# A change to a kernel

A Trainium2 kernel in Tile for eight cores. Each change is traced through the code before it is run; then its result is given, and at the end why.

## The inputs

From the reference program:

~~~python
kernel_name = 'mk_adj_ffn_d1_adj_r2_bdda69'
~~~

The reference program's inputs, by name, type and shape, before any split over the cores:

~~~text
x: bfloat16 [8192, 128]
adj: bfloat16 [8192, 8192]
L0_gnn_gcn_w: bfloat16 [128, 128]
L0_gnn_gcn_b: bfloat16 [128]
L0_gnn_ln_g: bfloat16 [128]
L0_gnn_ln_b: bfloat16 [128]
L0_gnn_w_in: bfloat16 [128, 512]
L0_gnn_conv_w: bfloat16 [256, 4]
L0_gnn_conv_b: bfloat16 [256]
L0_gnn_w_xp: bfloat16 [256, 40]
L0_gnn_w_dt: bfloat16 [8, 256]
L0_gnn_b_dt: bfloat16 [256]
L0_gnn_A_log: bfloat16 [256, 16]
L0_gnn_D_skip: bfloat16 [256]
L0_gnn_w_out: bfloat16 [256, 128]
L0_ffn_W_ih: bfloat16 [512, 128]
L0_ffn_W_hh: bfloat16 [512, 128]
L0_ffn_b_ih: bfloat16 [512]
L0_ffn_b_hh: bfloat16 [512]
L0_ffn_W_lin: bfloat16 [2, 128]
L0_ffn_b_lin: bfloat16 [2]
L0_ffn_fw_att: bfloat16 [1, 128]
L0_ffn_bw_att: bfloat16 [1, 128]
~~~

## The kernel

This version passes the check below. Parts that the changes do not touch are left out, as marked.

~~~python
import numpy as np
import concourse.bass as bass
from concourse import masks, mybir
A = mybir.ActivationFunctionType
O = mybir.AluOpType
BF = mybir.dt.bfloat16
F32 = mybir.dt.float32
G8 = [list(range(8))]
P = 128
NSEG = 4
NITER = 6
LAG = 4
RATE = 2.25
LOAD_HOPS = 5
ADJ_BUFS = 5
GATES = (0, 3, 1, 2)
EXP_LN = "natural_log_exp_and_others"
def input_shard_spec():
    return {}
class Kernel:
    def __init__(self, tc, ins, outs):
        self.tc, self.nc, self.ins, self.out = tc, tc.nc, ins, outs[0]
    def load_x(self, wp):
        nc = self.nc
        self.xo = wp.tile([P, NSEG, 2, P], BF, name="xo")
        xv = self.ins["x"].rearrange("(s r j p) d -> s p r j d", s=NSEG, r=8, j=2)
        for s in range(NSEG):
            (nc.sync, nc.scalar)[s % 2].dma_start(
                out=self.xo[:, s],
                in_=xv[s][:, bass.ds(self.pid, 1)].rearrange("p r j d -> p (r j) d"),
            )
        self.ident = wp.tile([P, P], BF, name="ident")
        masks.make_identity(nc, self.ident[:])
        self.eps = wp.tile([P, 1], F32, name="eps")
        nc.gpsimd.memset(self.eps[:], 1e-5)
        nc.scalar.preload_act_table_set(EXP_LN)
        self.rows_in = wp.tile([16, P], BF, name="rows_in")
        nc.gpsimd.memset(self.rows_in[:], 0.0)
        self.ones_row = wp.tile([1, 512], BF, name="ones_row")
    def load_consts(self, wp):
        nc, ins = self.nc, self.ins
        g = lambda k: ins["L0_gnn_" + k]
        f = lambda k: ins["L0_ffn_" + k]
        def get(q, name, shape, src, dtype=BF):
            t = wp.tile(shape, dtype, name=name)
            q.dma_start(out=t[:] if len(src.shape) == len(shape) else t[:].rearrange("p a b -> p (a b)"), in_=src)
            return t
        sy, po = nc.sync, nc.gpsimd
        row = lambda ap: ap.unsqueeze(0)
        self.gcn_w = get(sy, "gcn_w", [P, P], g("gcn_w")[:, :])
        self.gcn_b = get(sy, "gcn_b", [1, P], row(g("gcn_b")[:]))
        po.memset(self.ones_row[:], 1.0)
        R = self.rows_in
        sy.dma_start(out=R[0:1], in_=row(g("ln_g")[:]))
        sy.dma_start(out=R[1:2], in_=row(g("ln_b")[:]))
        sy.dma_start(out=R[2:4], in_=g("D_skip").rearrange("(m p) -> m p", p=P))
        sy.dma_start(out=R[4:5], in_=f("fw_att")[:, :])
        sy.dma_start(out=R[5:6], in_=f("bw_att")[:, :])
        sy.dma_start(out=R[6:8], in_=f("W_lin")[:, :])
        flat = g("A_log").rearrange("c n -> (c n)")
        for m in range(2):
            sy.dma_start(
                out=R[8 + 2 * m : 10 + 2 * m],
                in_=flat[bass.ds(self.pid * 256 + m * 2048, 256)].rearrange("(h l) -> h l", h=2),
            )
        self.w_in = get(sy, "w_in", [P, 512], g("w_in")[:, :])
        self.cw = get(
            sy, "cw", [P, 256, 4], g("conv_w")[:, :].rearrange("c k -> (c k)").unsqueeze(0).to_broadcast([P, 1024])
        )
        self.w_xp = get(po, "w_xp", [P, 2, 40], g("w_xp").rearrange("(m p) k -> p m k", p=P))
        self.w_dt = get(po, "w_dt", [8, 256], g("w_dt")[:, :])
        self.conv_row = get(po, "conv_row", [1, 256], row(g("conv_b")[:]))
        self.dt_row = get(po, "dt_row", [1, 256], row(g("b_dt")[:]))
        oh = np.zeros((32, 4, 8, 16), np.float32)
        for t in range(4):
            for c in range(8):
                oh[8 * t + c, t, c, :] = 1.0
        tab = nc.inline_tensor(oh.reshape(32, 512), name="oh_tab")
        self.oh = get(po, "oh", [32, 4, P], tab[:, :])
        tab = nc.inline_tensor(
            np.ascontiguousarray(oh.reshape(32, 4, 128).transpose(2, 1, 0)).reshape(128, 128), name="ohT_tab"
        )
        self.ohT = get(po, "ohT", [P, 4, 32], tab[:, :])
        self.w_out = get(po, "w_out", [P, 2, P], g("w_out").rearrange("(m p) d -> p m d", p=P))
        self.wih = get(po, "wih", [P, 4, P], f("W_ih").rearrange("(g p) d -> p g d", p=P))
        self.whh = get(po, "whh", [P, 4, P], f("W_hh").rearrange("(g p) d -> p g d", p=P))
        self.lb2 = wp.tile([2, 512], BF, name="lb2")
        po.dma_start(out=self.lb2[0:1], in_=row(f("b_ih")[:]))
        po.dma_start(out=self.lb2[1:2], in_=row(f("b_hh")[:]))
        self.blin = get(po, "blin", [P, 2], row(f("b_lin")[:]).to_broadcast([P, 2]))
        n = np.arange(32)
        before = (n[None, None, :] < (np.arange(4)[None, :] * 8 + np.arange(8)[:, None])[:, :, None]).astype(np.float32)
        tab = nc.inline_tensor(before.reshape(8, 128), name="before_tab")
        self.before = get(po, "before", [P, 4, 32], tab[bass.ds(self.pid, 1), :].to_broadcast([P, P]), F32)
    def prep_vectors(self, wp, pp):
        nc = self.nc
        ps = pp.tile([P, 8, P], BF, name="tp")
        nc.tensor.transpose(ps[:, 0, 0:16], self.rows_in[:], self.ident[0:16, 0:16])
        self.vec = wp.tile([P, 16], F32, name="vec")
        nc.scalar.activation(self.vec[:], ps[:, 0, 0:16], A.Copy)
        place = dict(ln_g=(0, 1), ln_b=(1, 1), D=(2, 2), fw=(4, 1), bw=(5, 1), W0=(6, 1), W1=(7, 1), alog=(8, 4))
        self.v = {k: self.vec[:, a : a + w] for k, (a, w) in place.items()}
    def prep_weights(self, wp, pp):
        nc = self.nc
        w_xp = self.w_xp
        self.wk = wp.tile([P, 4, 256], BF, name="wk")
        nc.vector.tensor_mul(
            self.wk[:],
            self.w_in[:, 0:256].unsqueeze(1).to_broadcast([P, 4, 256]),
            self.cw[:].rearrange("p c k -> p k c"),
        )
        ps = pp.tile([P, 8, P], BF, name="tp")
        for m in range(2):
            nc.tensor.transpose(ps[0:8, m], w_xp[:, m, 0:8], self.ident[:])
        xpT = wp.tile([8, 2, P], BF, name="xpT")
        nc.vector.tensor_copy(xpT[:], ps[0:8, 0:2])
        self.wc = wp.tile([P, 2, 256], BF, name="wc")
        pw = pp.tile([P, 512], F32, name="misc", bufs=1)
        for m in range(2):
            nc.tensor.matmul(pw[:, m * 256 : m * 256 + 256], xpT[:, m], self.w_dt[:], start=True, stop=True)
        nc.vector.tensor_copy(self.wc[:].rearrange("p m c -> p (m c)"), pw[:])
        self.Aneg = wp.tile([P, 4], F32, name="Aneg")
        nc.scalar.activation(self.Aneg[:], self.v["alog"], A.Exp)
        nc.vector.tensor_scalar(self.Aneg[:], self.Aneg[:], -1.0, None, O.mult)
    def prep_lstm(self, wp, pp):
        nc = self.nc
        self.wihT = wp.tile([P, 4, P], BF, name="wihT")
        self.whhT = wp.tile([P, 4, P], BF, name="whhT")
        for src, dst in ((self.wih, self.wihT), (self.whh, self.whhT)):
            ps = pp.tile([P, 8, P], BF, name="tp")
            for k in range(4):
                nc.tensor.transpose(ps[:, k], src[:, GATES[k]], self.ident[:])
            nc.scalar.activation(dst[:], ps[:, 0:4], A.Copy)
        e = nc.gpsimd
        self.ones2 = wp.tile([2, 512], BF, name="ones2")
        e.memset(self.ones2[:], 1.0)
        self.thr = wp.tile([P, 1], F32, name="thr")
        e.tensor_sub(self.thr[:], self.blin[:, 0:1], self.blin[:, 1:2])
        self.fmb = wp.tile([P, 1], F32, name="fmb")
        e.tensor_sub(self.fmb[:], self.v["fw"], self.v["bw"])
        nfw = wp.tile([P, 1], F32, name="nfw")
        e.tensor_scalar(nfw[:], self.v["fw"], -1.0, None, O.mult)
        self.diag = {}
        for key, sc in (("2", 2.0), ("nfw", nfw[:]), ("fmb", self.fmb[:])):
            t = wp.tile([P, P], BF, name="diag" + key)
            e.tensor_scalar(t[:], self.ident[:], sc, None, O.mult)
            self.diag[key] = t
        self.W1c = wp.tile([P, P], BF, name="W1c")
        e.tensor_copy(self.W1c[:], self.v["W1"].to_broadcast([P, P]))
        self.W0c = wp.tile([P, P], BF, name="W0c")
        e.tensor_scalar(self.W0c[:], self.v["W0"].to_broadcast([P, P]), -1.0, None, O.mult)
    def rstd(self, out, var):
        nc = self.nc
        nc.scalar.activation(out, var, A.Ln, bias=self.eps[:])
        nc.scalar.activation(out, out, A.Exp, scale=-0.5)
    def norm_x(self, sp, dst):
        nc, tc = self.nc, self.tc
        mine = sp.tile([P, 8, P], BF, name="xn_mine", bufs=1)
        mv = sp.tile([P, 8, 2], F32, name="mv", bufs=1)
        rs = sp.tile([P, 8], F32, name="rs8", bufs=1)
        with tc.collective(replica_groups=G8, shared_outs=[dst[:]], sems=1) as cc:
            (r,) = cc.sems
            n = 0
            for h in range(2):
                sl = slice(4 * h, 4 * h + 4)
                for i in range(4 * h, 4 * h + 4):
                    st = sp.tile([P, 6], F32, name="st", bufs=4)
                    nc.vector.bn_stats(st[:], self.xo[:, i // 2, i % 2])
                    nc.vector.bn_aggr(mv[:, i], st[:])
                self.rstd(rs[:, sl], mv[:, sl, 1])
            for h in range(2):
                sl = slice(4 * h, 4 * h + 4)
                for i in range(4 * h, 4 * h + 4):
                    (nc.gpsimd if i % 4 == 3 else nc.vector).tensor_scalar(
                        mine[:, i], self.xo[:, i // 2, i % 2], mv[:, i, 0:1], rs[:, i : i + 1], O.subtract, O.mult
                    )
                n += cc.remote_dma_broadcast_einops(
                    dst[:, :, sl], mine[:, sl], remote_sem=r, repeat="R p i d -> S p R i d"
                )
            cc.wait_inc(r, n, acquire=[dst[:]])
    def load_adj(self, n):
        if n >= 32:
            return
        s, j, hf = n // 8, n // 4 % 2, n % 4
        av = self.ins["adj"].rearrange("(s r j p) k -> s j r p k", s=NSEG, r=8, j=2)
        raw = self.pools["adj"].tile([P, 16, P], BF, name="raw")
        self.nc.sync.dma_start(
            out=raw[:].rearrange("p t k -> p (t k)"),
            in_=av[s][j][bass.ds(self.pid, 1), :, hf * 2048 : hf * 2048 + 2048].rearrange("r p k -> (r p) k"),
        )
        self.raws[n] = raw
    def adj_stream(self):
        nc = self.nc
        pp = self.pools["psum"]
        aT = {}
        todo = []
        def mm(q):
            b, hf = q // 4, q % 4
            if hf == 0:
                self.agg[b] = pp.tile([P, P], F32, name="agg", bufs=1)
            for k in range(16):
                nc.tensor.matmul(
                    self.agg[b][:], self.xn[:, k // 2, hf * 2 + k % 2], aT[q][:, k],
                    start=hf + k == 0, stop=hf == 3 and k == 15,
                )
            del aT[q]
            if hf == 3:
                aggT = self.pools["work"].tile([P, P], BF, name="aggT")
                nc.scalar.activation(aggT[:], self.agg.pop(b)[:], A.Copy)
                self.chains.append(self.rows(b, aggT))
        for q in range(32):
            raw = self.raws.pop(q)
            aT[q] = self.pools["adjT"].tile([P, 16, P], BF, name="aT")
            for i in range(2):
                ps = pp.tile([P, 8, P], BF, name="tp")
                for k in range(8):
                    nc.tensor.transpose(ps[:, k], raw[:, i * 8 + k], self.ident[:])
                if (q * 2 + i) % self.split == self.split - 1:
                    nc.vector.tensor_copy(aT[q][:, i * 8 : i * 8 + 8], ps[:])
                else:
                    nc.scalar.activation(aT[q][:, i * 8 : i * 8 + 8], ps[:], A.Copy)
                if i == 1:
                    self.load_adj(q + ADJ_BUFS)
                    todo.append(q)
                if len(todo) > LAG:
                    mm(todo.pop(0))
                if todo and q >= 2 * LAG and len(todo) > 1:
                    mm(todo.pop(0))
                yield
        while todo:
            mm(todo.pop(0))
            yield
    def rows(self, b, aggT):
        nc = self.nc
        sp, pp = self.pools["work"], self.pools["psum"]
        s, j = b // 2, b % 2
        if j == 0:
            self.hT[s] = self.pools["seg"].tile([P, 4 + 256], BF, name="hT")
        hT = self.hT[s]
        yield
        yield from self.take("misc")
        hp = pp.tile([P, 512], F32, name="misc", bufs=1)
        nc.tensor.matmul(hp[:, 0:P], aggT[:], self.gcn_w[:], start=True, stop=False)
        nc.tensor.matmul(hp[:, 0:P], self.ones_row[:, 0:P], self.gcn_b[:], start=False, stop=True)
        hr = sp.tile([P, P], F32, name="hr")
        nc.scalar.activation(hr[:], hp[:, 0:P], A.Relu)
        self.locks.discard("misc")
        yield
        st = sp.tile([P, 6], F32, name="st", bufs=4)
        mv = sp.tile([P, 2], F32, name="mv1")
        nc.vector.bn_stats(st[:], hr[:])
        nc.vector.bn_aggr(mv[:], st[:])
        rs = sp.tile([P, 1], F32, name="rs1")
        self.rstd(rs[:], mv[:, 1:2])
        yield
        hn = sp.tile([P, P], BF, name="hn")
        nc.vector.tensor_scalar(hn[:], hr[:], mv[:, 0:1], rs[:], O.subtract, O.mult)
        yield
        ps = pp.tile([P, 8, P], BF, name="tp")
        nc.tensor.transpose(ps[:, 0], hn[:], self.ident[:])
        nc.vector.tensor_scalar(
            hT[:, 4 + j * P : 4 + j * P + P], ps[:, 0], self.v["ln_g"], self.v["ln_b"], O.mult, O.add
        )
        if j == 1:
            self.chains.append(self.front(s))
        yield
    def take(self, key):
        while key in self.locks:
            yield
        self.locks.add(key)
    def front(self, s):
        nc, tc = self.nc, self.tc
        sp, pp, seg = self.pools["work"], self.pools["psum"], self.pools["seg"]
        yield from self.take("front")
        hT = self.hT.pop(s)
        edge = seg.tile([P, 9, 4], BF, name="edge")
# ... lines 277 to 286 left out
        sz = seg.tile([P, 2, 256], BF, name="sz")
        u = sp.tile([P, 2, 256], BF, name="u")
        flat = lambda t: t[:].rearrange("p m t -> p (m t)")
        zp = pp.tile([P, 512], F32, name="fr")
# ... lines 291 to 301 left out
        xc = pp.tile([P, 512], F32, name="fr")
# ... lines 303 to 312 left out
        dp = pp.tile([P, 512], F32, name="fr")
# ... lines 314 to 318 left out
        bc = pp.tile([P, 512], F32, name="fr")
        for k in range(2):
            nc.tensor.matmul(bc[0:32, 0:256], self.w_xp[:, k, 8:40], u[:, k], start=k == 0, stop=k == 1)
        sf = sp.tile([P, 512], F32, name="sf", bufs=1)
        nc.vector.tensor_scalar(sf[:], dp[:], 30.0, None, O.min)
        bcs = sp.tile([32, 256], BF, name="bcs")
        nc.vector.tensor_copy(bcs[:], bc[0:32, 0:256])
        yield
        nc.scalar.activation(sf[:], sf[:], A.Exp)
        nc.scalar.activation(sf[:], sf[:], A.Ln, bias=1.0)
        yield
        dd = sp.tile([P, 2, 2, 256], BF, name="dd")
        half = lambda t: t[:].rearrange("p (m t) -> p m t", m=2)
        nc.vector.tensor_tensor(dd[:, :, 0], half(sf), half(dp), O.max)
        nc.vector.tensor_mul(dd[:, :, 1], dd[:, :, 0], u[:])
        uds = seg.tile([P, 2, 256], BF, name="uds")
        rx = self.pools["dram"].tile([32, 2, 8, 256], BF, name="rx")
        bca = self.pools["dram"].tile([32, 8, 256], BF, name="bca")
        with tc.collective(replica_groups=G8, shared_outs=[rx[:], bca[:]], sems=1) as cc:
            (sem,) = cc.sems
            n = 0
# ... lines 340 to 353 left out
        for _ in range(LOAD_HOPS):
            yield
        self.loaded.add(s)
    def load_scan(self, s):
        nc = self.nc
        rx, bca, _, _ = self.ready[s]
        sp = self.pools["scan"]
        T = 2048
        dt = sp.tile([32, T], BF, name="dt")
        nc.sync.dma_start(out=dt[:], in_=rx[:, 0].rearrange("c r t -> c (r t)"))
        rep = {}
        for key, lo in (("B", 0), ("C", 16)):
            rep[key] = sp.tile([P, T], BF, name=key + "rep")
            nc.sync.dma_start(
                out=rep[key][:],
                in_=bca[lo : lo + 16].rearrange("n r t -> n (r t)").unsqueeze(0).to_broadcast([8, 16, T]),
            )
            if key == "B":
                self.load_dtu(s, 0)
        self.reps[s] = (dt, rep)
    def load_dtu(self, s, t):
        rx = self.ready[s][0]
        dtu = self.pools["scan"].tile([P, 2048], BF, name="dtu")
        self.nc.sync.dma_start(
            out=dtu[:],
            in_=rx[8 * t : 8 * t + 8, 1].rearrange("c r t -> c (r t)").unsqueeze(1).to_broadcast([8, 16, 2048]),
        )
        self.dtus[s, t] = dtu
    def decays(self, s, t, half):
        nc = self.nc
        dt = self.reps[s][0]
        if half == 0:
            self.dAs[s, t] = self.pools["scan"].tile([P, 2048], F32, name="dA")
        dA = self.dAs[s, t]
        for c in range(2 * half, 2 * half + 2):
            ps = self.pools["psum"].tile([P, 512], F32, name="rep")
            nc.tensor.matmul(ps[:], self.oh[:, t], dt[:, c * 512 : c * 512 + 512], start=True, stop=True)
            nc.scalar.activation(dA[:, c * 512 : c * 512 + 512], ps[:], A.Exp, scale=self.Aneg[:, t : t + 1])
    def scan_step(self, s, t, c):
        nc = self.nc
        sp = self.pools["scan"]
        dA, dtu, rep = self.dAs[s, t], self.dtus[s, t], self.reps[s][1]
        if c == 0:
            self.h = sp.tile([P, 2048], BF, name="h")
            self.chs.setdefault(s, []).append(sp.tile([P, 2048], BF, name="hc", bufs=6))
        h, hc = self.h, self.chs[s][t]
        sl = slice(c * 1024, c * 1024 + 1024)
        nc.vector.tensor_mul(dtu[:, sl], dtu[:, sl], rep["B"][:, sl])
        init = h[:, 1023:1024] if c else (0.0 if s == 0 else self.state[:, t : t + 1])
        nc.vector.tensor_tensor_scan(h[:, sl], dA[:, sl], dtu[:, sl], init, O.mult, O.add)
        if c == 1 and s < NSEG - 1:
            nc.gpsimd.tensor_copy(self.state[:, t : t + 1], h[:, 2047:2048])
        nc.gpsimd.tensor_mul(hc[:, sl], h[:, sl], rep["C"][:, sl])
        ns, nt = (s, t + 1) if t < 3 else (s + 1, 0)
        if c == 0 and t < 3:
            self.load_dtu(s, t + 1)
        if ns in self.loaded and ((ns, nt) not in self.dAs or c == 1):
            for half in (range(2) if c == 1 and (ns, nt) not in self.dAs else (c,)):
                self.decays(ns, nt, half)
    def back(self, s):
        nc, tc = self.nc, self.tc
        sp, pp, seg = self.pools["work"], self.pools["psum"], self.pools["seg"]
        _, _, sz, uds = self.ready.pop(s)
# ... lines 417 to 419 left out
        yp = pp.tile([P, 512], F32, name="misc", bufs=1)
# ... lines 421 to 427 left out
        ys = sp.tile([P, 8, 2, 32], BF, name="ys")
        nc.scalar.activation(ys[:].rearrange("p r j c -> p (r j c)"), yp[:], A.Copy)
        self.locks.discard("misc")
        yT = sp.tile([P, 8, 2, 32], BF, name="yT")
# ... lines 432 to 441 left out
        tmp = sp.tile([P, 2, 2, P], BF, name="tmp", bufs=1)
# ... lines 443 to 449 left out
        ps = pp.tile([P, 8, P], BF, name="tp")
# ... lines 451 to 453 left out
        y2 = sp.tile([P, 2, 256], BF, name="y2")
        yv = ps[:, 0:4].rearrange("p (m j) t -> p m (j t)", m=2)
        nc.vector.tensor_mul(y2[:], yv, sz[:])
        nc.vector.tensor_add(y2[:], y2[:], uds[:])
        yield
        both = sp.tile([P, 2, 2, P], BF, name="both")
        yield from self.take("misc")
        x2 = pp.tile([P, 512], F32, name="misc", bufs=1)
        mv = sp.tile([P, 2, 2], F32, name="mv2")
        rs = sp.tile([P, 2], F32, name="rs2")
        for j in range(2):
# ... lines 465 to 468 left out
            st = sp.tile([P, 6], F32, name="st", bufs=4)
            nc.vector.bn_stats(st[:], xj)
            nc.vector.bn_aggr(mv[:, j], st[:])
        self.rstd(rs[:], mv[:, :, 1])
        yield
        nc.scalar.activation(both[:, 0], x2[:, 0:256].rearrange("p (j d) -> p j d", j=2), A.Copy)
        for j in range(2):
            nc.vector.tensor_scalar(
                both[:, 1, j], x2[:, j * P : j * P + P], mv[:, j, 0:1], rs[:, j : j + 1], O.subtract, O.mult
            )
        self.locks.discard("misc")
        yield
        ps = pp.tile([P, 8, P], BF, name="tp")
# ... lines 482 to 486 left out
        dst = self.x2all[:, :, s * 2048 : s * 2048 + 2048].rearrange("p v (r t) -> p v r t", r=8)
        with tc.collective(replica_groups=G8, shared_outs=[dst], sems=1) as cc:
            (sem,) = cc.sems
            n = cc.remote_dma_broadcast_einops(dst, snd, remote_sem=sem, repeat="R p v t -> S p v R t")
            cc.wait_inc(sem, n, acquire=[dst])
        yield
    def lstm(self, lp, pp):
        nc, tc = self.nc, self.tc
        G = pp.tile([P, 2, 4, 512], F32, name="G", bufs=1)
# ... lines 496 to 499 left out
        for it in range(NITER):
            E = lp.tile([P, 40, 2], F32, name="E", bufs=2)
            nc.gpsimd.memset(E[:, 0:1], 0.0)
            for hf in range(2):
# ... lines 504 to 515 left out
                io = lp.tile([P, 2, 512], BF, name="io")
                sf = lp.tile([P, 512], F32, name="sf")
                tg = lp.tile([P, 512], BF, name="tg")
# ... lines 519 to 522 left out
                c = lp.tile([P, 2, 256], F32, name="c")
# ... lines 524 to 527 left out
                th = lp.tile([P, 2, 256], BF, name="th")
                nc.scalar.activation(th[:], c[:], A.Tanh)
                H = lp.tile([P, 2, 256], BF, name="H%d" % hf)
                nc.vector.tensor_mul(H[:], th[:], two(io[:, 1]))
                D = lp.tile([P, 2, 257], BF, name="D%d" % hf)
# ... lines 533 to 538 left out
                snd = lp.tile([P, 2, 2], F32, name="snd%d" % hf)
# ... lines 540 to 542 left out
                with tc.collective(replica_groups=G8, shared_outs=[dst], sems=1) as cc:
                    (sem,) = cc.sems
                    n = cc.remote_dma_broadcast_einops(dst, snd[:], remote_sem=sem, repeat="R p s v -> S p s R v")
                    cc.wait_inc(sem, n, acquire=[dst])
                old = bnd[hf]
                bnd[hf] = lp.tile([P, 2, 2], F32, name="bnd%d" % hf)
# ... lines 549 to 558 left out
    def attention(self, lp, pp):
        nc, tc = self.nc, self.tc
        w = lp.tile([P, 4, 256], BF, name="w", bufs=1)
        inc = lp.tile([P, 4, 256], BF, name="inc", bufs=1)
        tot = lp.tile([P, 4], F32, name="tot", bufs=1)
        one = lp.tile([P, 256], BF, name="one", bufs=1)
        nc.gpsimd.memset(one[:], 1.0)
        for hf in range(2):
            H = self.H[hf]
            ps = pp.tile([P, 2, 256], F32, name="lg", bufs=2)
# ... lines 569 to 575 left out
        tots = lp.tile([P, 4, 8], F32, name="tots", bufs=1)
# ... lines 577 to 581 left out
        m8 = lp.tile([P, 4, 32], F32, name="m8", bufs=1)
        nc.vector.tensor_mul(m8[:], tv.unsqueeze(1).to_broadcast([P, 4, 32]), self.before[:])
        off = lp.tile([P, 4], F32, name="off", bufs=1)
        al = lp.tile([P, 1], F32, name="al", bufs=1)
# ... lines 586 to 589 left out
        cb = lp.tile([P, 4, P], BF, name="cb", bufs=1)
        nc.vector.tensor_copy(cb[:], off[:].unsqueeze(2).to_broadcast([P, 4, P]))
        po = pp.tile([P, 4, 2, P], F32, name="po", bufs=1)
        res = lp.tile([P, 4, 2, P], BF, name="res", bufs=1)
        for s in range(4):
            H = self.H[s // 2][:, s % 2]
# ... lines 596 to 608 left out
        fin = lp.tile([P, 4, 8, 2 * P], BF, name="fin", bufs=1)
# ... lines 610 to 619 left out
    def hop(self):
        for g in list(self.chains):
            if next(g, "end") == "end":
                self.chains.remove(g)
    def pipeline(self, wp, pp):
        adj = self.adj_stream()
        self.split = 2
        n = 0
        while 0 not in self.loaded:
            next(adj, None)
            if n == 5:
                self.prep_vectors(wp, pp)
            if n == 8:
                self.prep_weights(wp, pp)
            self.hop()
            n += 1
        self.split = 4
        self.decays(0, 0, 0)
        self.decays(0, 0, 1)
        credit = 0.0
        for s in range(NSEG):
            while s not in self.loaded:
                next(adj, None)
                self.hop()
            if (s, 0) not in self.dAs:
                self.decays(s, 0, 0)
                self.decays(s, 0, 1)
            for t in range(4):
                for c in range(2):
                    self.scan_step(s, t, c)
                    for _ in range(3):
                        self.hop()
                        credit += RATE / 3
                        if credit >= 1.0:
                            credit -= 1.0
                            next(adj, None)
            if s == 0:
                self.prep_lstm(wp, pp)
            self.chains.append(self.back(s))
        while self.chains:
            self.hop()
    def run(self):
        nc, tc = self.nc, self.tc
        self.pid = nc.partition_id()
        self.vpid = self.gpid = self.pid
        self.chains, self.locks, self.loaded, self.agg = [], set(), set(), {}
        self.raws, self.hT, self.ready, self.reps, self.dtus, self.dAs, self.chs = {}, {}, {}, {}, {}, {}, {}
        with tc.sbuf_pool(name="w", bufs=1) as wp, tc.tile_pool(name="keep", bufs=1, space=bass.MemoryType.DRAM) as kp:
            self.x2all = kp.tile([P, 2, 8192], BF, name="x2all")
            self.xT = wp.tile([P, NSEG, 2, 256], BF, name="xT")
            self.state = wp.tile([P, 4], F32, name="state")
            with (
                tc.sbuf_pool(name="xn", bufs=1) as xp,
                tc.sbuf_pool(name="adj", bufs=ADJ_BUFS) as ap,
                tc.sbuf_pool(name="adjT", bufs=6) as atp,
                tc.sbuf_pool(name="work", bufs=2) as sp,
                tc.sbuf_pool(name="seg", bufs=3) as seg,
                tc.sbuf_pool(name="scan", bufs=2) as scp,
                tc.tile_pool(name="dram", bufs=2, space=bass.MemoryType.DRAM) as dp,
                tc.psum_pool(name="ps", bufs=2) as pp,
                tc.manual_schedule(),
            ):
                self.pools = dict(adj=ap, adjT=atp, work=sp, seg=seg, scan=scp, dram=dp, psum=pp)
                self.xn = xp.tile([P, 8, 8, P], BF, name="xn")
                self.load_x(wp)
                for n in range(ADJ_BUFS):
                    self.load_adj(n)
                self.norm_x(sp, self.xn)
                self.load_consts(wp)
                self.pipeline(wp, pp)
            with tc.sbuf_pool(name="lstm", bufs=2) as lp:
                with tc.psum_pool(name="ps2", bufs=1) as pp, tc.manual_schedule():
                    self.lstm(lp, pp)
                with tc.psum_pool(name="ps3", bufs=1) as pp:
                    self.attention(lp, pp)
def kernel(tc, ins, outs):
    Kernel(tc, ins, outs).run()
~~~

## The check

Each version is built for the chip and then run in the instruction-level simulator with its race detector on. The run must end, and the outputs must be finite and agree with the reference within bounds. A version can fail by a data race, a semaphore race, a deadlock, NaN or inf, wrong values, a read of memory that it has not written, or a refusal by the build. The simulator fills memory that was never written with NaN and refuses most reads of bytes that still belong to an earlier tile. Tile gives a tile its slot at its first write; tiles of one tag take their slots in the order in which the code first writes them, while other ready work may be reordered; a deadlock over slots is found when the kernel is built.

## Change 1, to the kernel above

~~~diff
--- before.py
+++ after.py
@@ -5,14 +5,16 @@
 O = mybir.AluOpType
 BF = mybir.dt.bfloat16
 F32 = mybir.dt.float32
+U32 = mybir.dt.uint32
 G8 = [list(range(8))]
 P = 128
 NSEG = 4
 NITER = 6
-LAG = 4
 RATE = 2.25
-LOAD_HOPS = 5
-ADJ_BUFS = 5
+LOAD_HOPS = 6
+DVE_HOP = 3
+ADJ_BUFS = 3
+ON_PE = [False] * 8 + [True] * 8
 GATES = (0, 3, 1, 2)
 EXP_LN = "natural_log_exp_and_others"
 def input_shard_spec():
@@ -22,13 +24,14 @@
         self.tc, self.nc, self.ins, self.out = tc, tc.nc, ins, outs[0]
     def load_x(self, wp):
         nc = self.nc
+        self.xl = wp.tile([P, 2, 2, 2, P], BF, name="xl")
+        xv = self.ins["x"].rearrange("(h p r f) d -> p r h (f d)", h=2, p=P, r=8)
+        for h in range(2):
+            (nc.sync, nc.scalar)[h].dma_start(
+                out=self.xl[:, h].rearrange("p b e d -> p (b e d)"),
+                in_=xv[:, bass.ds(self.pid, 1), h].rearrange("p o f -> p (o f)"),
+            )
         self.xo = wp.tile([P, NSEG, 2, P], BF, name="xo")
-        xv = self.ins["x"].rearrange("(s r j p) d -> s p r j d", s=NSEG, r=8, j=2)
-        for s in range(NSEG):
-            (nc.sync, nc.scalar)[s % 2].dma_start(
-                out=self.xo[:, s],
-                in_=xv[s][:, bass.ds(self.pid, 1)].rearrange("p r j d -> p (r j) d"),
-            )
         self.ident = wp.tile([P, P], BF, name="ident")
         masks.make_identity(nc, self.ident[:])
         self.eps = wp.tile([P, 1], F32, name="eps")
@@ -37,40 +40,44 @@
         self.rows_in = wp.tile([16, P], BF, name="rows_in")
         nc.gpsimd.memset(self.rows_in[:], 0.0)
         self.ones_row = wp.tile([1, 512], BF, name="ones_row")
-    def load_consts(self, wp):
-        nc, ins = self.nc, self.ins
+    def fetch(self, q, name, shape, src, dtype=BF):
+        t = self.wp.tile(shape, dtype, name=name)
+        q.dma_start(out=t[:] if len(src.shape) == len(shape) else t[:].rearrange("p a b -> p (a b)"), in_=src)
+        return t
+    def load_consts_early(self):
+        nc, ins, get = self.nc, self.ins, self.fetch
         g = lambda k: ins["L0_gnn_" + k]
         f = lambda k: ins["L0_ffn_" + k]
-        def get(q, name, shape, src, dtype=BF):
-            t = wp.tile(shape, dtype, name=name)
-            q.dma_start(out=t[:] if len(src.shape) == len(shape) else t[:].rearrange("p a b -> p (a b)"), in_=src)
-            return t
-        sy, po = nc.sync, nc.gpsimd
         row = lambda ap: ap.unsqueeze(0)
-        self.gcn_w = get(sy, "gcn_w", [P, P], g("gcn_w")[:, :])
-        self.gcn_b = get(sy, "gcn_b", [1, P], row(g("gcn_b")[:]))
-        po.memset(self.ones_row[:], 1.0)
+        ac, po = nc.scalar, nc.gpsimd
         R = self.rows_in
-        sy.dma_start(out=R[0:1], in_=row(g("ln_g")[:]))
-        sy.dma_start(out=R[1:2], in_=row(g("ln_b")[:]))
-        sy.dma_start(out=R[2:4], in_=g("D_skip").rearrange("(m p) -> m p", p=P))
-        sy.dma_start(out=R[4:5], in_=f("fw_att")[:, :])
-        sy.dma_start(out=R[5:6], in_=f("bw_att")[:, :])
-        sy.dma_start(out=R[6:8], in_=f("W_lin")[:, :])
+        self.gcn_w = get(ac, "gcn_w", [P, P], g("gcn_w")[:, :])
+        self.gcn_b = get(ac, "gcn_b", [1, P], row(g("gcn_b")[:]))
+        ac.dma_start(out=R[0:1], in_=row(g("ln_g")[:]))
+        ac.dma_start(out=R[1:2], in_=row(g("ln_b")[:]))
+        ac.dma_start(out=R[2:4], in_=g("D_skip").rearrange("(m p) -> m p", p=P))
+        ac.dma_start(out=R[4:5], in_=f("fw_att")[:, :])
+        ac.dma_start(out=R[5:6], in_=f("bw_att")[:, :])
+        ac.dma_start(out=R[6:8], in_=f("W_lin")[:, :])
         flat = g("A_log").rearrange("c n -> (c n)")
         for m in range(2):
-            sy.dma_start(
+            ac.dma_start(
                 out=R[8 + 2 * m : 10 + 2 * m],
                 in_=flat[bass.ds(self.pid * 256 + m * 2048, 256)].rearrange("(h l) -> h l", h=2),
             )
-        self.w_in = get(sy, "w_in", [P, 512], g("w_in")[:, :])
-        self.cw = get(
-            sy, "cw", [P, 256, 4], g("conv_w")[:, :].rearrange("c k -> (c k)").unsqueeze(0).to_broadcast([P, 1024])
-        )
+        self.w_in = get(po, "w_in", [P, 512], g("w_in")[:, :])
+        self.cw = get(po, "cw", [1, 1024], row(g("conv_w")[:, :].rearrange("c k -> (c k)")))
         self.w_xp = get(po, "w_xp", [P, 2, 40], g("w_xp").rearrange("(m p) k -> p m k", p=P))
         self.w_dt = get(po, "w_dt", [8, 256], g("w_dt")[:, :])
         self.conv_row = get(po, "conv_row", [1, 256], row(g("conv_b")[:]))
         self.dt_row = get(po, "dt_row", [1, 256], row(g("b_dt")[:]))
+    def load_consts_late(self):
+        nc, ins, get = self.nc, self.ins, self.fetch
+        g = lambda k: ins["L0_gnn_" + k]
+        f = lambda k: ins["L0_ffn_" + k]
+        row = lambda ap: ap.unsqueeze(0)
+        po = nc.gpsimd
+        po.memset(self.ones_row[:], 1.0)
         oh = np.zeros((32, 4, 8, 16), np.float32)
         for t in range(4):
             for c in range(8):
@@ -82,16 +89,22 @@
         )
         self.ohT = get(po, "ohT", [P, 4, 32], tab[:, :])
         self.w_out = get(po, "w_out", [P, 2, P], g("w_out").rearrange("(m p) d -> p m d", p=P))
+        xv = ins["x"].rearrange("(s r j p) d -> s p r j d", s=NSEG, r=8, j=2)
+        for s in range(NSEG):
+            po.dma_start(
+                out=self.xo[:, s],
+                in_=xv[s][:, bass.ds(self.gpid, 1)].rearrange("p r j d -> p (r j) d"),
+            )
         self.wih = get(po, "wih", [P, 4, P], f("W_ih").rearrange("(g p) d -> p g d", p=P))
         self.whh = get(po, "whh", [P, 4, P], f("W_hh").rearrange("(g p) d -> p g d", p=P))
-        self.lb2 = wp.tile([2, 512], BF, name="lb2")
+        self.lb2 = self.wp.tile([2, 512], BF, name="lb2")
         po.dma_start(out=self.lb2[0:1], in_=row(f("b_ih")[:]))
         po.dma_start(out=self.lb2[1:2], in_=row(f("b_hh")[:]))
         self.blin = get(po, "blin", [P, 2], row(f("b_lin")[:]).to_broadcast([P, 2]))
         n = np.arange(32)
         before = (n[None, None, :] < (np.arange(4)[None, :] * 8 + np.arange(8)[:, None])[:, :, None]).astype(np.float32)
         tab = nc.inline_tensor(before.reshape(8, 128), name="before_tab")
-        self.before = get(po, "before", [P, 4, 32], tab[bass.ds(self.pid, 1), :].to_broadcast([P, P]), F32)
+        self.before = get(po, "before", [P, 4, 32], tab[bass.ds(self.gpid, 1), :].to_broadcast([P, P]), F32)
     def prep_vectors(self, wp, pp):
         nc = self.nc
         ps = pp.tile([P, 8, P], BF, name="tp")
@@ -104,11 +117,16 @@
         nc = self.nc
         w_xp = self.w_xp
         self.wk = wp.tile([P, 4, 256], BF, name="wk")
-        nc.vector.tensor_mul(
-            self.wk[:],
-            self.w_in[:, 0:256].unsqueeze(1).to_broadcast([P, 4, 256]),
-            self.cw[:].rearrange("p c k -> p k c"),
-        )
+        for h in range(2):
+            cs = pp.tile([P, 512], F32, name="rep")
+            nc.tensor.matmul(
+                cs[:], self.ones_row[:, 0:P], self.cw[:, h * 512 : h * 512 + 512], start=True, stop=True
+            )
+            nc.vector.tensor_mul(
+                self.wk[:, :, h * P : h * P + P],
+                self.w_in[:, h * P : h * P + P].unsqueeze(1).to_broadcast([P, 4, P]),
+                cs[:].rearrange("p (c k) -> p k c", k=4),
+            )
         ps = pp.tile([P, 8, P], BF, name="tp")
         for m in range(2):
             nc.tensor.transpose(ps[0:8, m], w_xp[:, m, 0:8], self.ident[:])
@@ -155,6 +173,8 @@
         nc.scalar.activation(out, out, A.Exp, scale=-0.5)
     def norm_x(self, sp, dst):
         nc, tc = self.nc, self.tc
+        xl = self.xl[:].rearrange("p h b e d -> p (h b e) d")
+        dv = dst[:].rearrange("p h (r b) e d -> p h r (b e d)", r=8)
         mine = sp.tile([P, 8, P], BF, name="xn_mine", bufs=1)
         mv = sp.tile([P, 8, 2], F32, name="mv", bufs=1)
         rs = sp.tile([P, 8], F32, name="rs8", bufs=1)
@@ -165,70 +185,98 @@
                 sl = slice(4 * h, 4 * h + 4)
                 for i in range(4 * h, 4 * h + 4):
                     st = sp.tile([P, 6], F32, name="st", bufs=4)
-                    nc.vector.bn_stats(st[:], self.xo[:, i // 2, i % 2])
+                    nc.vector.bn_stats(st[:], xl[:, i])
                     nc.vector.bn_aggr(mv[:, i], st[:])
                 self.rstd(rs[:, sl], mv[:, sl, 1])
             for h in range(2):
                 sl = slice(4 * h, 4 * h + 4)
                 for i in range(4 * h, 4 * h + 4):
                     (nc.gpsimd if i % 4 == 3 else nc.vector).tensor_scalar(
-                        mine[:, i], self.xo[:, i // 2, i % 2], mv[:, i, 0:1], rs[:, i : i + 1], O.subtract, O.mult
+                        mine[:, i], xl[:, i], mv[:, i, 0:1], rs[:, i : i + 1], O.subtract, O.mult
                     )
                 n += cc.remote_dma_broadcast_einops(
-                    dst[:, :, sl], mine[:, sl], remote_sem=r, repeat="R p i d -> S p R i d"
+                    dv[:, h], mine[:, sl].rearrange("p i d -> p (i d)"), remote_sem=r, repeat="R p f -> S p R f"
                 )
             cc.wait_inc(r, n, acquire=[dst[:]])
     def load_adj(self, n):
-        if n >= 32:
+        if n >= 16:
             return
-        s, j, hf = n // 8, n // 4 % 2, n % 4
-        av = self.ins["adj"].rearrange("(s r j p) k -> s j r p k", s=NSEG, r=8, j=2)
-        raw = self.pools["adj"].tile([P, 16, P], BF, name="raw")
-        self.nc.sync.dma_start(
-            out=raw[:].rearrange("p t k -> p (t k)"),
-            in_=av[s][j][bass.ds(self.pid, 1), :, hf * 2048 : hf * 2048 + 2048].rearrange("r p k -> (r p) k"),
-        )
+        nc = self.nc
+        s, j, h = n // 4, n // 2 % 2, n % 2
+        cols = slice(h * 4096, h * 4096 + 4096)
+        raw = self.pools["adj"].tile([P, 4096], BF, name="raw")
+        if ON_PE[n]:
+            av = self.ins["adj"].rearrange("(s r j p) k -> s j r p k", s=NSEG, r=8, j=2)
+            nc.sync.dma_start(
+                out=raw[:], in_=av[s][j][bass.ds(self.pid, 1), :, cols].rearrange("r p k -> (r p) k")
+            )
+        else:
+            av = self.ins["adj"].rearrange("(s r j g p) k -> s j r p g k", s=NSEG, r=8, j=2, g=4)
+            for a in range(4):
+                lo = h * 4096 + a * 1024
+                nc.sync.dma_start(
+                    out=raw[32 * a : 32 * a + 32].rearrange("p (g k) -> p g k", g=4),
+                    in_=av[s][j][bass.ds(self.pid, 1), :, :, lo : lo + 1024].rearrange("r p g k -> (r p) g k"),
+                )
         self.raws[n] = raw
     def adj_stream(self):
         nc = self.nc
         pp = self.pools["psum"]
-        aT = {}
         todo = []
-        def mm(q):
-            b, hf = q // 4, q % 4
-            if hf == 0:
-                self.agg[b] = pp.tile([P, P], F32, name="agg", bufs=1)
-            for k in range(16):
-                nc.tensor.matmul(
-                    self.agg[b][:], self.xn[:, k // 2, hf * 2 + k % 2], aT[q][:, k],
-                    start=hf + k == 0, stop=hf == 3 and k == 15,
-                )
-            del aT[q]
-            if hf == 3:
-                aggT = self.pools["work"].tile([P, P], BF, name="aggT")
-                nc.scalar.activation(aggT[:], self.agg.pop(b)[:], A.Copy)
-                self.chains.append(self.rows(b, aggT))
-        for q in range(32):
-            raw = self.raws.pop(q)
-            aT[q] = self.pools["adjT"].tile([P, 16, P], BF, name="aT")
-            for i in range(2):
-                ps = pp.tile([P, 8, P], BF, name="tp")
+        def products(count):
+            for _ in range(count):
+                if not todo:
+                    return
+                n, aT, i = todo.pop(0)
+                blk, h = n // 2, n % 2
+                if h + i == 0:
+                    self.agg[blk] = pp.tile([P, P], F32, name="agg", bufs=1)
                 for k in range(8):
-                    nc.tensor.transpose(ps[:, k], raw[:, i * 8 + k], self.ident[:])
-                if (q * 2 + i) % self.split == self.split - 1:
-                    nc.vector.tensor_copy(aT[q][:, i * 8 : i * 8 + 8], ps[:])
-                else:
-                    nc.scalar.activation(aT[q][:, i * 8 : i * 8 + 8], ps[:], A.Copy)
-                if i == 1:
-                    self.load_adj(q + ADJ_BUFS)
-                    todo.append(q)
-                if len(todo) > LAG:
-                    mm(todo.pop(0))
-                if todo and q >= 2 * LAG and len(todo) > 1:
-                    mm(todo.pop(0))
-                yield
+                    b, e = i * 4 + k // 2, k % 2
+                    if ON_PE[n]:
+                        moving = aT[:, (2 * b + e) * P : (2 * b + e) * P + P]
+                    else:
+                        moving = aT[:].rearrange("p (g b r e) -> p b e g r", g=4, b=16, r=32)[:, b, e]
+                    nc.tensor.matmul(
+                        self.agg[blk][:], self.xn[:, h, b, e], moving,
+                        start=h + i + k == 0, stop=h == 1 and i == 3 and k == 7,
+                    )
+                if h == 1 and i == 3:
+                    aggT = self.pools["work"].tile([P, P], BF, name="aggT")
+                    nc.scalar.activation(aggT[:], self.agg.pop(blk)[:], A.Copy)
+                    self.chains.append([0, self.rows(blk, aggT)])
+        for n in range(16):
+            raw = self.raws.pop(n)
+            aT = self.pools["adjT"].tile([P, 4096], BF, name="aT")
+            if ON_PE[n]:
+                rv = raw[:].rearrange("p (k b e) -> p b e k", b=16, e=2)
+                for i in range(4):
+                    ps = pp.tile([P, 8, P], BF, name="tp")
+                    for k in range(8):
+                        nc.tensor.transpose(ps[:, k], rv[:, i * 4 + k // 2, k % 2], self.ident[:])
+                    nc.scalar.activation(
+                        aT[:, i * 1024 : i * 1024 + 1024], ps[:].rearrange("p k r -> p (k r)"), A.Copy
+                    )
+                    if i == 3:
+                        self.load_adj(n + ADJ_BUFS)
+                    todo.append((n, aT, i))
+                    if len(todo) > 4:
+                        products(len(todo) - 4)
+                    yield
+            else:
+                for i in range(2):
+                    sl = slice(i * 2048, i * 2048 + 2048)
+                    nc.vector.transpose(
+                        out=aT[:, sl].bitcast(U32).rearrange("p (q r) -> p q r", r=32),
+                        in_=raw[:, sl].bitcast(U32).rearrange("p (g c b) -> p g b c", g=2, c=32),
+                    )
+                    if i == 1:
+                        self.load_adj(n + ADJ_BUFS)
+                    products(2)
+                    yield
+                todo += [(n, aT, i) for i in range(4)]
         while todo:
-            mm(todo.pop(0))
+            products(2)
             yield
     def rows(self, b, aggT):
         nc = self.nc
@@ -250,19 +298,20 @@
         mv = sp.tile([P, 2], F32, name="mv1")
         nc.vector.bn_stats(st[:], hr[:])
         nc.vector.bn_aggr(mv[:], st[:])
+        yield DVE_HOP
         rs = sp.tile([P, 1], F32, name="rs1")
         self.rstd(rs[:], mv[:, 1:2])
         yield
         hn = sp.tile([P, P], BF, name="hn")
         nc.vector.tensor_scalar(hn[:], hr[:], mv[:, 0:1], rs[:], O.subtract, O.mult)
-        yield
+        yield DVE_HOP
         ps = pp.tile([P, 8, P], BF, name="tp")
         nc.tensor.transpose(ps[:, 0], hn[:], self.ident[:])
-        nc.vector.tensor_scalar(
-            hT[:, 4 + j * P : 4 + j * P + P], ps[:, 0], self.v["ln_g"], self.v["ln_b"], O.mult, O.add
+        nc.scalar.activation(
+            hT[:, 4 + j * P : 4 + j * P + P], ps[:, 0], A.Identity, bias=self.v["ln_b"], scale=self.v["ln_g"]
         )
         if j == 1:
-            self.chains.append(self.front(s))
+            self.chains.append([0, self.front(s)])
         yield
     def take(self, key):
         while key in self.locks:
@@ -322,8 +371,8 @@
         sf = sp.tile([P, 512], F32, name="sf", bufs=1)
         nc.vector.tensor_scalar(sf[:], dp[:], 30.0, None, O.min)
         bcs = sp.tile([32, 256], BF, name="bcs")
-        nc.vector.tensor_copy(bcs[:], bc[0:32, 0:256])
-        yield
+        nc.scalar.activation(bcs[:], bc[0:32, 0:256], A.Copy)
+        yield DVE_HOP
         nc.scalar.activation(sf[:], sf[:], A.Exp)
         nc.scalar.activation(sf[:], sf[:], A.Ln, bias=1.0)
         yield
@@ -331,6 +380,7 @@
         half = lambda t: t[:].rearrange("p (m t) -> p m t", m=2)
         nc.vector.tensor_tensor(dd[:, :, 0], half(sf), half(dp), O.max)
         nc.vector.tensor_mul(dd[:, :, 1], dd[:, :, 0], u[:])
+        yield DVE_HOP
         uds = seg.tile([P, 2, 256], BF, name="uds")
         rx = self.pools["dram"].tile([32, 2, 8, 256], BF, name="rx")
         bca = self.pools["dram"].tile([32, 8, 256], BF, name="bca")
@@ -368,7 +418,7 @@
                 out=rep[key][:],
                 in_=bca[lo : lo + 16].rearrange("n r t -> n (r t)").unsqueeze(0).to_broadcast([8, 16, T]),
             )
-            if key == "B":
+            if key == "B" and s == 0:
                 self.load_dtu(s, 0)
         self.reps[s] = (dt, rep)
     def load_dtu(self, s, t):
@@ -389,25 +439,38 @@
             ps = self.pools["psum"].tile([P, 512], F32, name="rep")
             nc.tensor.matmul(ps[:], self.oh[:, t], dt[:, c * 512 : c * 512 + 512], start=True, stop=True)
             nc.scalar.activation(dA[:, c * 512 : c * 512 + 512], ps[:], A.Exp, scale=self.Aneg[:, t : t + 1])
+    def inputs(self, s, t, c):
+        if (s, t) not in self.dtus:
+            self.load_dtu(s, t)
+        dtu, B = self.dtus[s, t], self.reps[s][1]["B"]
+        sl = slice(c * 1024, c * 1024 + 1024)
+        self.nc.vector.tensor_mul(dtu[:, sl], dtu[:, sl], B[:, sl])
     def scan_step(self, s, t, c):
         nc = self.nc
         sp = self.pools["scan"]
+        if (s, t, c) not in self.multiplied:
+            self.inputs(s, t, c)
         dA, dtu, rep = self.dAs[s, t], self.dtus[s, t], self.reps[s][1]
         if c == 0:
             self.h = sp.tile([P, 2048], BF, name="h")
             self.chs.setdefault(s, []).append(sp.tile([P, 2048], BF, name="hc", bufs=6))
+            if t < 3:
+                self.load_dtu(s, t + 1)
+            elif s + 1 in self.reps:
+                self.load_dtu(s + 1, 0)
         h, hc = self.h, self.chs[s][t]
         sl = slice(c * 1024, c * 1024 + 1024)
-        nc.vector.tensor_mul(dtu[:, sl], dtu[:, sl], rep["B"][:, sl])
+        ns, nt = (s, t) if c == 0 else (s, t + 1) if t < 3 else (s + 1, 0)
+        if ns in self.loaded:
+            self.inputs(ns, nt, 1 - c)
+            self.multiplied.add((ns, nt, 1 - c))
         init = h[:, 1023:1024] if c else (0.0 if s == 0 else self.state[:, t : t + 1])
         nc.vector.tensor_tensor_scan(h[:, sl], dA[:, sl], dtu[:, sl], init, O.mult, O.add)
         if c == 1 and s < NSEG - 1:
             nc.gpsimd.tensor_copy(self.state[:, t : t + 1], h[:, 2047:2048])
         nc.gpsimd.tensor_mul(hc[:, sl], h[:, sl], rep["C"][:, sl])
         ns, nt = (s, t + 1) if t < 3 else (s + 1, 0)
-        if c == 0 and t < 3:
-            self.load_dtu(s, t + 1)
-        if ns in self.loaded and ((ns, nt) not in self.dAs or c == 1):
+        if ns in self.loaded:
             for half in (range(2) if c == 1 and (ns, nt) not in self.dAs else (c,)):
                 self.decays(ns, nt, half)
     def back(self, s):
@@ -455,7 +518,7 @@
         yv = ps[:, 0:4].rearrange("p (m j) t -> p m (j t)", m=2)
         nc.vector.tensor_mul(y2[:], yv, sz[:])
         nc.vector.tensor_add(y2[:], y2[:], uds[:])
-        yield
+        yield DVE_HOP
         both = sp.tile([P, 2, 2, P], BF, name="both")
         yield from self.take("misc")
         x2 = pp.tile([P, 512], F32, name="misc", bufs=1)
@@ -469,6 +532,7 @@
             st = sp.tile([P, 6], F32, name="st", bufs=4)
             nc.vector.bn_stats(st[:], xj)
             nc.vector.bn_aggr(mv[:, j], st[:])
+        yield DVE_HOP
         self.rstd(rs[:], mv[:, :, 1])
         yield
         nc.scalar.activation(both[:, 0], x2[:, 0:256].rearrange("p (j d) -> p j d", j=2), A.Copy)
@@ -477,7 +541,7 @@
                 both[:, 1, j], x2[:, j * P : j * P + P], mv[:, j, 0:1], rs[:, j : j + 1], O.subtract, O.mult
             )
         self.locks.discard("misc")
-        yield
+        yield DVE_HOP
         ps = pp.tile([P, 8, P], BF, name="tp")
         for j in range(2):
             for v in range(2):
@@ -618,24 +682,28 @@
             in_=fin[:].rearrange("p s r f -> p (s r) f"),
         )
     def hop(self):
-        for g in list(self.chains):
-            if next(g, "end") == "end":
-                self.chains.remove(g)
+        for e in list(self.chains):
+            e[0] -= 1
+            if e[0] <= 0:
+                w = next(e[1], "end")
+                if w == "end":
+                    self.chains.remove(e)
+                else:
+                    e[0] = (w if self.scanning else 1) if w else 1
     def pipeline(self, wp, pp):
         adj = self.adj_stream()
-        self.split = 2
+        self.scanning = False
         n = 0
         while 0 not in self.loaded:
             next(adj, None)
+            if n == 3:
+                self.load_consts_late()
+                self.prep_vectors(wp, pp)
             if n == 5:
-                self.prep_vectors(wp, pp)
-            if n == 8:
                 self.prep_weights(wp, pp)
             self.hop()
             n += 1
-        self.split = 4
-        self.decays(0, 0, 0)
-        self.decays(0, 0, 1)
+        self.scanning = True
         credit = 0.0
         for s in range(NSEG):
             while s not in self.loaded:
@@ -655,13 +723,15 @@
                             next(adj, None)
             if s == 0:
                 self.prep_lstm(wp, pp)
-            self.chains.append(self.back(s))
+            self.chains.append([0, self.back(s)])
+        self.scanning = False
         while self.chains:
             self.hop()
     def run(self):
         nc, tc = self.nc, self.tc
         self.pid = nc.partition_id()
         self.vpid = self.gpid = self.pid
+        self.multiplied = set()
         self.chains, self.locks, self.loaded, self.agg = [], set(), set(), {}
         self.raws, self.hT, self.ready, self.reps, self.dtus, self.dAs, self.chs = {}, {}, {}, {}, {}, {}, {}
         with tc.sbuf_pool(name="w", bufs=1) as wp, tc.tile_pool(name="keep", bufs=1, space=bass.MemoryType.DRAM) as kp:
@@ -671,7 +741,7 @@
             with (
                 tc.sbuf_pool(name="xn", bufs=1) as xp,
                 tc.sbuf_pool(name="adj", bufs=ADJ_BUFS) as ap,
-                tc.sbuf_pool(name="adjT", bufs=6) as atp,
+                tc.sbuf_pool(name="adjT", bufs=3) as atp,
                 tc.sbuf_pool(name="work", bufs=2) as sp,
                 tc.sbuf_pool(name="seg", bufs=3) as seg,
                 tc.sbuf_pool(name="scan", bufs=2) as scp,
@@ -680,12 +750,13 @@
                 tc.manual_schedule(),
             ):
                 self.pools = dict(adj=ap, adjT=atp, work=sp, seg=seg, scan=scp, dram=dp, psum=pp)
-                self.xn = xp.tile([P, 8, 8, P], BF, name="xn")
+                self.xn = xp.tile([P, 2, 16, 2, P], BF, name="xn")
+                self.wp = wp
                 self.load_x(wp)
+                self.load_consts_early()
                 for n in range(ADJ_BUFS):
                     self.load_adj(n)
                 self.norm_x(sp, self.xn)
-                self.load_consts(wp)
                 self.pipeline(wp, pp)
             with tc.sbuf_pool(name="lstm", bufs=2) as lp:
                 with tc.psum_pool(name="ps2", bufs=1) as pp, tc.manual_schedule():
~~~

### Trace

1. Hunks in order.
   - Constants: `U32`, `LOAD_HOPS = 6`, `DVE_HOP = 3`, `ADJ_BUFS = 3`, `ON_PE`; `LAG` goes.
   - `load_x`: new tile `xl` [P,2,2,2,P]; `xo` now loaded later on gpsimd.
   - Constants split into early (ACT and Pool queues) and late; `cw` becomes [1,1024]; `fetch` uses `self.wp`.
   - `prep_weights`: `cw` broadcast by matmul into tag `rep`.
   - `norm_x`: source `xl`, destination view `dv` of `xn` [P,2,16,2,P].
   - `load_adj`: 16 tiles of [P,4096], two layouts.
   - `adj_stream`: VectorE transposes for n 0..7, TensorE for 8..15; `aT` [P,4096], three slots.
   - `rows`, `front`, `back`: extra or longer yields; two VectorE operations move to ScalarE.
   - `load_scan`, `inputs`, `scan_step`: `dtu` loads and products move ahead.
   - `hop`, `pipeline`, `run`: chain entries are `[count, generator]`; `multiplied`, `scanning`.

2. Does `xn` name the nodes that the adjacency columns name? `"(h p r f) d -> p r h (f d)"` gives f = 8192/(2·128·8) = 4, so a node is h·4096 + p·32 + r·4 + f, with f = 2b+e. `dv` splits 16 into (r=8, b=2). Hence `xn[p,h,b,e]` holds node h·4096 + 32p + 2b + e. `mine[:, sl]` flattens to 512 elements and `dv[:, h]` is [P,8,512], matching `R p f -> S p R f`.

3. TensorE layout, n = 8..15: `"p (k b e) -> p b e k"` puts column 32k+2b+e at k. The transpose leaves k on partitions. Its slot is i·8+k, equal to 2b+e for b = i·4+k//2, and `moving` reads `(2b+e)*P`. Node and partition agree with step 2.

4. VectorE layout, n = 0..7: partition 32a+p, group g holds row 32g+p, columns a·1024..+1023. One half is 2048 bf16, or 1024 words = 2·32·16 for (g,c,b). A 32×32 block transpose moves c to partition 32a+c and row to r. The output is then (g,b,r,e), and the partition stands for columns (32a+c)·32 + 2b+e, as in step 2. `moving` views [P,4,32] with row 32g+r in order, 128 columns for `agg`. The operand moves 32-bit pairs in SBUF, within the 32×32 limit that the Trainium skill's VectorE page gives. Whether the builder objects to ranks [P,2,16,32] against [P,32,32] is not shown.

5. Can a product read an unfinished `aT`? For n<8, `todo +=` follows both halves. For n≥8, entry i reads columns i·1024..+1023, just written.
   - First trips: steps 0,1 fill n=0; steps 2,3 consume its four entries while n=1 fills.
   - Middle: n=8 starts with four entries of n=7; each step appends one and pops one, so (7,3) goes at step 19.
   - Last: n=15 ends at step 47 and `products(2)` drains at 48 and 49.
   At most two `aT` are live in three slots. `load_adj(n + 3)` follows the last read of raw n. `agg` starts at h+i+k = 0 and stops at h=1, i=3, k=7, and is copied before the next one starts.

6. Are constants written before use? `ones_row` is memset at n=3; prep_weights runs at n=5. Block 0 completes at step 5, so `rows(0)` joins after prep_weights is skipped over or rather just before it in code; its first hop follows it.

7. Wording of step 6 corrected: at n=5 `next(adj)` appends `rows(0)`, then prep_weights issues, then `hop` runs. `ln_g`, `ln_b` come from n=3. `oh` and `Aneg` are ready before the first `decays`. `cw` [1,1024] is written under that name by `fetch`; `"p (c k) -> p k c"` picks channel h·128+c. That product has one PSUM input. `self.wp` is set before both loaders. Casting transfers (`oh`, `ohT`) stay on gpsimd.

8. Could `dtu`, two slots, block itself? At (s,t,0) `load_dtu(s,t+1)` takes the slot of t−1, whose scan is already issued. At t=3 the load for (s+1,0) takes the slot of t=2. `inputs` loads only if the key is absent. Products: (0,0,0) by the first `if`, (0,0,1) before scan c=0, (0,1,0) at c=1. Each later half is recorded in `multiplied`, so none is done twice. At s=3, t=3, `ns=4` is not in `loaded`.

9. `decays`: c=0 makes half 0; c=1 makes half 1, or both when the key is new. The removed calls before the loop are covered by `if (s, 0) not in self.dAs`. `dA` alternates two slots without overtaking.

10. PSUM: `tp` 2, `misc` 1, `agg` 1, `fr` 2, `rep` 2: eight banks, unchanged.

11. SBUF, visible tiles, bytes per partition: scan 81920; xn 16384; adj 24576; adjT 24576; w about 28600; work about 23000; seg about 7920. Total about 207000, against about 208 KiB. That is about 5.7 KiB below; a tile in an unseen line would narrow it. No overflow is shown.

12. Chains: every printed append is a two-element list, and `hop` removes finished ones. A None yield gives 1, so `take` still polls each hop. `misc` is held across `yield DVE_HOP` in `back`, but its holder always advances, so the lock ends.

13. Does the earlier stream make a segment overtake slots? Blocks finishing segments 0..3 now complete at steps 9, 19, 35, 49, formerly 19, 33, 49, 64. `rows` and `front` gain one yield each, plus one `LOAD_HOPS`, so scanning starts about 7 steps earlier too. Segment 2 arrives about 7 stream steps (3 scan steps) earlier relative to scan 0, but `DVE_HOP` adds about ten hops, or three scan steps, once scanning. `load_dtu(0,3)` comes at scan step 4; segment 2's sends trail scan start by some 20 hops or more, past step 6. Segment 3's `sz`, three slots, must follow `back(0)`; the `front` lock helps, but its release and the first `sz` write are left out. This stays open, unproved either way.

14. ScalarE replacements: `A.Identity` with fp32 [P,1] scale and bias computes scale·in+bias, the old affine; reading bf16 PSUM is legal on ScalarE. The `bcs` copy reads fp32 PSUM into SBUF bf16.

15. Weighing: no printed line yields a wrong index, an unwritten read or a second multiply. The remaining risks are slot timing of `sz` against `back(0)` (a build deadlock), SBUF room, and the shape of the 32-bit transpose. The riskiest new access is the pair transpose read through `moving`; `todo += [(n, aT, i) for i in range(4)]` after both halves, with the index match of step 4, closes it. The forecast is a pass.

Verdict before the run: it passes the check (chance of passing: 70 in 100).

### Result

The version passed the check.

## Why change 1 passed

A near version deadlocked:

~~~text
concourse.bass_interp.DeadlockException: Deadlock detected!
Tile dA_1280 (needed by I-1283, InstActivation from kernel.py::441) is waiting for a slot of tag 'dA' (without tag= or offset=, a tile's tag is its name) of pool 'scan' (bufs=2); all of that tag's slots are held by dA_1020, dA_1152.
Tile rep_1331 (needed by I-1332, InstMatmult from kernel.py::440) is waiting for a slot of tag 'rep' (without tag= or offset=, a tile's tag is its name) of pool 'ps' (bufs=2); all of that tag's slots are held by rep_1281, rep_1284.
[cut]
~~~

From that version to this one:

~~~diff
--- before.py
+++ after.py
@@ -419,5 +419,5 @@
                 in_=bca[lo : lo + 16].rearrange("n r t -> n (r t)").unsqueeze(0).to_broadcast([8, 16, T]),
             )
-            if key == "B":
+            if key == "B" and s == 0:
                 self.load_dtu(s, 0)
         self.reps[s] = (dt, rep)
@@ -441,4 +441,6 @@
             nc.scalar.activation(dA[:, c * 512 : c * 512 + 512], ps[:], A.Exp, scale=self.Aneg[:, t : t + 1])
     def inputs(self, s, t, c):
+        if (s, t) not in self.dtus:
+            self.load_dtu(s, t)
         dtu, B = self.dtus[s, t], self.reps[s][1]["B"]
         sl = slice(c * 1024, c * 1024 + 1024)
@@ -455,4 +457,6 @@
             if t < 3:
                 self.load_dtu(s, t + 1)
+            elif s + 1 in self.reps:
+                self.load_dtu(s + 1, 0)
         h, hc = self.h, self.chs[s][t]
         sl = slice(c * 1024, c * 1024 + 1024)
~~~

The version passes because no `dtu` load takes a slot whose release lies behind its own consumer. Tag `dtu` has two slots. The look-ahead `self.inputs(ns, nt, 1 - c)` puts the product for (s,t+1), half 0, on VectorE before the scan of (s,t), half 1. So tile (s,t+1) must reuse the slot of (s,t−1), already scanned.

In the near version `if key == "B":` also loaded (s+1,0) from `load_scan`, whose call is in lines left out and can fall mid-scan. If that falls after the load of (0,t+1) and before that of (0,t+2), (1,0) takes the slot of (0,t), and (0,t+2) must wait for (0,t+1). Its last reader, the second-half scan, stands behind the product that needs (0,t+2). `tc.manual_schedule()` keeps VectorE in code order, so the two wait on each other.

The message names `dA_1280` waiting on `dA_1020` and `dA_1152`, and `rep_1331` on two `rep` tiles: likely the ScalarE and TensorE backlog of that stopped scan. It is cut before any `dtu` line.

Here `and s == 0`, the `elif s + 1 in self.reps:` load at t=3, and the load inside `inputs` restore scan order. The kernel before the change kept the early load safely: it multiplied each half in its own step, after the earlier scan.

On a chip. No chip run of this version is shown, and a pass in the simulator leaves that open.

The trace in hindsight. The forecast was right. Step 8 decided it: the load "takes the slot of t−1, whose scan is already issued", and at t=3 that of t=2. It put the product (0,0,1) before its scan, but did not say that the product for the next t also precedes the current second-half scan on VectorE, and step 15 put the riskiest access in the pair transpose instead.

Step 1, "`dtu` loads and products move ahead", is false for the first tile of each segment after 0: the load of (s+1,0) moves back from `load_scan` to t=3 or to `inputs`. Step 6, "joins after prep_weights is skipped over", is false, and step 7 corrects it: `rows(0)` is appended before `prep_weights` at n=5.

Step 13 rested on left-out lines; the pass settles its `sz` doubt, and those on space and the transpose's shape.

To carry over. When products are issued a step ahead of an in-order scan, list the loads of a two-slot tag in code order. Check that each takes a slot whose last reader is issued before the new tile's first consumer, above all for loads that a separate chain inserts.
